# A change to a kernel

A Trainium2 kernel in raw Bass. Each change is traced through the code before it is run; then its result is given, and at the end why.

## The inputs

From the reference program:

~~~python
kernel_name = 'mk_flamingo_gated_d2_seqx_r4_f7f04f'
~~~

The reference program's inputs, by name, type and shape:

~~~text
x: float32 [1, 2048, 256]
ctx_1024: float32 [1, 1601, 256]
mask_BxS2_bf1: bool [1, 1601]
g_xattn: float32 [2]
g_ffn: float32 [2]
L0_xattn_gm: float32 [256]
L0_xattn_bm: float32 [256]
L0_xattn_gl: float32 [256]
L0_xattn_bl: float32 [256]
L0_xattn_Wq: float32 [256, 1024]
L0_xattn_Wk: float32 [256, 1024]
L0_xattn_Wv: float32 [256, 1024]
L0_xattn_Wo: float32 [1024, 256]
L0_ffn_W1: float32 [1024, 256]
L0_ffn_b1: float32 [1024]
L0_ffn_W2: float32 [256, 1024]
L0_ffn_b2: float32 [256]
L0_ffn_scale: float32 []
L1_xattn_Wq: float32 [256, 256]
L1_xattn_bq: float32 [256]
L1_xattn_Wk: float32 [256, 256]
L1_xattn_bk: float32 [256]
L1_xattn_Wv: float32 [256, 256]
L1_xattn_bv: float32 [256]
L1_xattn_Wo: float32 [256, 256]
L1_xattn_bo: float32 [256]
L1_ffn_wqkv: float32 [2, 256, 1536]
L1_ffn_q_scale: float32 [2, 64]
L1_ffn_k_scale: float32 [2, 64]
L1_ffn_wo: float32 [2, 512, 256]
L1_ffn_ln_g: float32 [2, 256]
L1_ffn_ln_b: float32 [2, 256]
L1_ffn_w1: float32 [2, 256, 1364]
L1_ffn_b1: float32 [2, 1364]
L1_ffn_w2: float32 [2, 682, 256]
L1_ffn_b2: float32 [2, 256]
~~~

## The kernel

This version passes the check below. Parts that the changes do not touch are left out, as marked.

~~~python
import numpy as np
import concourse.bass as bass
from concourse import mybir
from contextlib import ExitStack
fp32 = mybir.dt.float32
fp16 = mybir.dt.float16
bf16 = mybir.dt.bfloat16
int32 = mybir.dt.int32
ALU = mybir.AluOpType
ACT = mybir.ActivationFunctionType
AX = mybir.AxisListType
P = 128
S, D = 2048, 256
# ... lines 14 to 28 left out
LEAD = 2
ds = bass.ds
FF_SCALE = 32.0
def scaled_hi(engine, hi, x):
    return engine.tensor_scalar(hi, x, FF_SCALE, None, ALU.mult)
def scaled_lo(engine, lo, x, hi):
    return engine.scalar_tensor_tensor(out=lo, in0=x, scalar=FF_SCALE, in1=hi, op0=ALU.mult, op1=ALU.subtract)
def take_hi(engine, hi, x):
    return engine.tensor_copy(hi, x)
def take_lo(engine, lo, x, hi):
    return engine.tensor_tensor(lo, x, hi, ALU.subtract)
# ... lines 40 to 44 left out
def chunk_loop(engine, chunks, lead, body):
    lead(0, 0)
    with engine.Fori(0, chunks // 2 - 1) as cc:
# ... lines 48 to 51 left out
class Memory:
    def __init__(self, nc, ctx):
        self.nc, self.ctx, self.sems, self.free = nc, ctx, {}, []
        self.X = self.sbuf("X", [P, ST, D])
        self.ident = self.sbuf("ident", [P, P])
        self.gate = self.sbuf("gate", [P, 4])
        self.mean = self.sbuf("mean", [P, ST])
        self.rstd = self.sbuf("rstd", [P, ST])
        self.spare = self.sbuf("spare", [P, 2, 1024])
        self.PS = ctx.enter_context(nc.psum_tensor("PS", [P, 8, BANK], fp32))
    def sbuf(self, name, shape, dtype=fp32):
        return self.ctx.enter_context(self.nc.sbuf_tensor(name, shape, dtype))
    def sem(self, name):
        self.sems[name] = self.free.pop() if self.free else self.ctx.enter_context(self.nc.semaphore(name))
        return self.sems[name]
    def give_back(self, prefix, sp):
        ended = [self.sems.pop(name) for name in list(self.sems) if name.startswith(prefix)]
        for sem in ended:
# ... lines 70 to 74 left out
        sb = lambda n, s, d=fp32: own.enter_context(nc.sbuf_tensor(f"{name}_{n}", s, d))
# ... lines 76 to 165 left out
def score_maxima_dve(nc, m, dve, spans, partial, negated, at, row, scored, reduced, base_s, base_r):
    with dve.Fori(0, ST) as t:
        for s, (c0, n) in enumerate(spans):
# ... lines 169 to 182 left out
class LoraStart:
    PAIRED, GROUPS = 8, 3
    def __init__(self, nc, m, w1_d, scale_d, ident_d):
# ... lines 186 to 191 stand in the diff
            m.sem(f"b_{n}") for n in ("w1_in", "small_in", "pairs_in", "scaled"))
        self.scale_ready, self.first_done, self.first_hi, self.first_split = (
            m.sem(f"b_{n}") for n in ("scale_ready", "first", "first_hi", "first_split"))
        self.SMALL_IN, self.PAIRS_IN = (self.GROUPS + 1) * 16, 2 * self.GROUPS * 16
    def load_small(self, sp):
        n = self.PAIRED
        sp.dma_start(self.scale[:], self.scale_d.partition_broadcast(P)).then_inc(self.small_in, 16)
        for g in range(self.GROUPS):
# ... lines 200 to 213 stand in the diff
        kv_hi, kv_lo = sb("kv_hi", [P, DK, KEYS], fp16), sb("kv_lo", [P, DK, KEYS], fp16)
        aff = sb("aff", [P, 4, DK])
        valid, valid_w = sb("valid", [P, KT]), sb("valid_w", [P, KT])
        aux_k, aux_q = sb("aux_k", [P, KEYS], fp16), sb("aux_q", [P, S], fp16)
        gate_raw = sb("gate_raw", [P, 4])
        mask_in, valid_in = sb("mask", [P, CTX], mybir.dt.uint8), sb("valid_in", [P, CT], mybir.dt.uint8)
        K_hi, K_lo = ([sb(f"K_{part}{e}", [P, KEYS], fp16) for e in range(2)] for part in ("hi", "lo"))
        Q_hi, Q_lo = ([sb(f"Q_{part}{e}", [P, S], fp16) for e in range(2)] for part in ("hi", "lo"))
# ... lines 222 to 226 left out
        w_hi, w_lo = ([sb(f"w{n}_{part}", [P, DK, P], fp16) for n in "qkv"] for part in ("hi", "lo"))
        W_SCALE = 64.0
        wo = sb("wo", [P, D])
        wo_hi, wo_lo = sb("wo_hi", [P, D], fp16), sb("wo_lo", [P, D], fp16)
        heads_hi, heads_lo = sb("heads_hi", [P, S], fp16), sb("heads_lo", [P, S], fp16)
# ... lines 232 to 235 left out
        squares = [[sb(f"squares{j}{i}", [P, BANK], bf16) for i in range(4)] for j in range(2)]
        head_ones = sb("head_ones", [P, 32], bf16)
        peaks, top, bound = sb("peaks", [P, 3]), sb("top", [1, 3]), sb("bound", [1, 1])
# ... lines 239 to 245 stand in the diff
        means = [(sb("ctx_mean", [P, CT]), sb("ctx_rstd", [P, CT])), (m.mean, m.rstd)]
        ctx_tile = lambda t: probs[t // 4][:, t % 4 * D:(t % 4 + 1) * D]
# ... lines 248 to 280 left out
        w_hi_done, w_split = m.sem("a_w_hi"), m.sem("a_w_split")
# ... lines 282 to 314 left out
        def pairs(engine, pair):
            for i in range(PAIRS):
                pair(i, i % 2, i == 0, i == PAIRS - 1)
        with nc.Block() as block:
            @block.sync
            def _(sp):
                def load_w(i):
                    if i:
                        sp.wait_ge(w_split, i * 3)
# ... lines 324 to 346 left out
                lora.load_small(sp)
                for i in range(PAIRS - 1):
                    load_w(i + 1)
# ... lines 350 to 356 stand in the diff
                nc.gpsimd.memset(ones[:], 1.0)
                nc.gpsimd.memset(head_ones[:], 0.0).then_inc(ones_done, 1)
                pool.wait_ge(ones_done, 1)
                for h in range(2):
                    nc.gpsimd.memset(head_ones[64 * h:64 * h + 64, h:h + 1], 1.0).then_inc(ones_done, 1)
                def split_wo(i):
# ... lines 363 to 369 left out
                    take_lo(nc.gpsimd, wo_lo[:], wo[:], wo_hi[:]).then_inc(wo_split, 1)
                def split_heads(i, c):
# ... lines 372 to 375 left out
                    take_lo(nc.gpsimd, heads_lo[:, cols], heads_outT[:, cols], heads_hi[:, cols]).then_inc(heads_split, 1)
# ... lines 377 to 382 left out
            def _(pe):
                def project(i, u, bank):
                    if u == 0:
                        pe.wait_ge(w_split, (i + 1) * 3)
                    products = [(w_lo, kv_hi), (w_hi, kv_lo), (w_hi, kv_hi)]
                    if u < NORMS:
                        c0, n = kcols[u] if u < NKU else (LAT0 + (u - NKU) * BANK, BANK)
                        for j, (w, kv) in enumerate(products):
# ... lines 391 to 393 left out
                    else:
                        t0 = (u - NORMS) * 4
                        for t in range(t0, min(t0 + 4, KT)):
                            for j, (w, kv) in enumerate(products):
# ... lines 398 to 421 left out
                def score(i, n, e, guarded):
# ... lines 423 to 429 left out
                    for j, (k, q) in enumerate(products):
# ... lines 431 to 468 left out
                def maxima(i, e):
                    pe.wait_ge(max_cleared, i + 1)
                    for h in range(2):
                        rows = slice(64 * h, 64 * h + 64)
                        base = (i * 2 + h) * MAX_REDUCED
                        for t in range(ST):
                            queries = slice(t * P, (t + 1) * P)
                            for s, (c0, n) in enumerate(spans):
                                pe.wait_ge(max_reduced, base + (t * len(spans) + s))
                                for b in range(-(-n // BANK)):
                                    k0, w = c0 + b * BANK, min(BANK, n - b * BANK)
                                    for j, (q, k) in enumerate(((Q_hi[e], K_hi[e]), (Q_hi[e], K_lo[e]),
# ... lines 481 to 545 left out
                def turn_group(G):
                    pe.wait_ge(ln_staged, G + 1)
                    if G >= 2:
                        pe.wait_ge(ln_moved, G - 1)
                    for k in range(DK):
                        for j in range(len(GROUPS[G][1])):
                            last = nc.tensor.transpose(m.PS[:, LN_BANK + 2 * (G % 2) + k, j * P:(j + 1) * P],
                                                       staged[G % 2][:, j * D + k * P:j * D + (k + 1) * P], m.ident[:])
                    last.then_inc(ln_turned, 1)
# ... lines 555 to 568 left out
                turn_group(0)
                turn_group(1)
                first_units([0])
                turn_group(2)
                first_units([1])
                turn_group(3)
                first_units([2, 12])
                turn_group(4)
                first_units([13])
                turn_group(5)
                first_units([14, 3])
                turn_group(6)
                first_units([4])
                turn_group(7)
# ... lines 583 to 593 left out
                pairs(pe, pair)
                total(PAIRS - 1, CHUNKS - 1)
                for u, bank in enumerate(LAST_MIX_BANKS):
# ... lines 597 to 602 left out
            def _(act):
                def move_group(G):
                    act.wait_ge(ln_turned, G + 1)
                    if G >= 2:
                        act.wait_ge(ln_split, G - 1)
                    kind, tiles, c0 = GROUPS[G]
                    n = len(tiles) * P
                    for k in range(DK):
                        for out in (turned_kv(G, k)[:, 0:n], kv_hi[:, k, c0:c0 + n]):
                            last = nc.scalar.activation(out, m.PS[:, LN_BANK + 2 * (G % 2) + k, 0:n], ACT.Identity,
                                                        scale=aff[:, 2 * kind, k:k + 1], bias=aff[:, 2 * kind + 1, k:k + 1])
                    last.then_inc(ln_moved, 1)
# ... lines 615 to 670 left out
                move_group(0)
                move_group(1)
# ... lines 673 to 675 left out
                move_group(2)
                take_first([1])
                move_group(3)
                take_first([2])
                move_group(4)
                move_group(5)
                take_first([3])
                move_group(6)
                take_first([4])
                move_group(7)
# ... lines 686 to 689 left out
                pairs(act, pair)
# ... lines 691 to 693 left out
                    nc.scalar.activation(heads_hi[:, cols], heads_outT[:, cols], ACT.Copy).then_inc(last_hi, 1)
                nc.scalar.preload_act_table(ACT.Sqrt)
                act.wait_ge(lora.w1_in, 16)
# ... lines 697 to 702 stand in the diff
                def chain(ins):
                    steps[0] += 1
                    ins.then_inc(ln_step, 1)
# ... lines 706 to 739 left out
                def stage(G):
                    if G >= 2:
                        dve.wait_ge(ln_turned, G - 1)
                    kind, tiles, _ = GROUPS[G]
                    mean, rstd = means[kind]
                    for j, t in enumerate(tiles):
                        x = m.X[:, t, :] if kind else ctx_tile(t)
                        last = nc.vector.tensor_scalar(staged[G % 2][:, j * D:(j + 1) * D], x, mean[:, t:t + 1], rstd[:, t:t + 1],
                                                       ALU.subtract, ALU.mult)
                    last.then_inc(ln_staged, 1)
# ... lines 750 to 760 left out
                def split_weight(i, j):
# ... lines 762 to 764 left out
                    if j % 2 == 0:
                        nc.vector.tensor_scalar(w_hi[w][:], wqkv[w][:], W_SCALE, None, ALU.mult).then_inc(w_hi_done, 1)
                        return
                    dve.wait_ge(w_hi_done, i * 3 + w + 1)
                    nc.vector.scalar_tensor_tensor(out=w_lo[w][:], in0=wqkv[w][:], scalar=W_SCALE, in1=w_hi[w][:],
                                                   op0=ALU.mult, op1=ALU.subtract).then_inc(w_split, 1)
# ... lines 771 to 815 left out
                def invert(i, c, j):
                    if j < PARTS:
                        dve.wait_ge(totalled, i * CHUNKS + (c + 1))
                        part = slice(j * P, (j + 1) * P)
                        nc.vector.reciprocal(inverse[:, part], m.PS[:, TOTAL, part]).then_inc(inverted, 1)
# ... lines 821 to 839 left out
                def scale_half(j):
                    part = slice(j * 2 * P, (j + 1) * 2 * P)
# ... lines 842 to 845 left out
                    nc.vector.tensor_tensor(heads, heads, inverse[:, part], ALU.mult).then_inc(heads_done, 1)
                    dve.wait_ge(last_hi, j + 1)
                    take_lo(nc.vector, heads_lo[:, cols], heads, heads_hi[:, cols]).then_inc(last_split, 1)
# ... lines 849 to 915 left out
                stage(0)
                stage(1)
# ... lines 918 to 922 left out
                stage(2)
# ... lines 924 to 929 left out
                stage(3)
                invert_second()
                stage(4)
# ... lines 933 to 939 left out
                stage(5)
                take_first([2, 12])
                split_group(4)
                stage(6)
# ... lines 944 to 946 left out
                stage(7)
# ... lines 948 to 965 left out
                dve.wait_ge(lora.small_in, lora.SMALL_IN)
                nc.vector.tensor_scalar(lora.scale[:], lora.scale[:], FF_SCALE, None, ALU.mult).then_inc(lora.scale_ready, 1)
                dve.wait_ge(bounded, 1)
                pairs(dve, pair)
# ... lines 970 to 990 left out
                def norm_first():
                    dve.wait_ge(root_done, 4)
                    chain(nc.vector.reciprocal(m.rstd[:, 0:4], head_work[:, 7, :]))
                    nc.vector.tensor_scalar(first[:], m.X[:, 0, :], m.mean[:, 0:1], m.rstd[:, 0:1],
                                            ALU.subtract, ALU.mult).then_inc(lora.first_done, 1)
                    dve.wait_ge(lora.first_done, 1)
                    take_hi(nc.vector, first_parts[:, 0, :], first[:]).then_inc(lora.first_hi, 1)
                    dve.wait_ge(lora.first_hi, 1)
                    take_lo(nc.vector, first_parts[:, 1, :], first[:], first_parts[:, 0, :]).then_inc(lora.first_split, 1)
                for u, bank in enumerate(LAST_MIX_BANKS):
# ... lines 1001 to 1007 stand in the diff
def lora_ffn(nc, m, lora, b1_d, w2_d, b2_d, prefetch):
    CH = S // BANK
    ROWS = lora.GROUPS * lora.PAIRED
    UPDATES = (0, 2, 1, 3, 4, 5, 6, 7)
    with ExitStack() as own:
        sb = lambda n, s, d=fp32: own.enter_context(nc.sbuf_tensor(f"b_{n}", s, d))
        W1T, W2T = lora.W1T, sb("W2T", [P, HT, D])
        b1, b2, scale, pairs = sb("b1", [P, HT]), sb("b2", [P, 2, D]), lora.scale, lora.pairs
# ... lines 1016 to 1019 left out
        blocks1, blocks2 = sb("blocks1", [ROWS, 4, D], fp16), sb("blocks2", [ROWS, 4, 4, D // 4], fp16)
        hidden = [sb(f"hidden{i}", [P, BANK]) for i in range(4)]
        hidden_hi, hidden_lo = ([sb(f"hidden_{part}{i}", [P, HT, BANK], fp16) for i in range(2)] for part in ("hi", "lo"))
# ... lines 1023 to 1028 stand in the diff
        blocked, outer, updated = (m.sem(f"b_{n}") for n in ("blocked", "outer", "updated"))
        up, acted, down, biased, added = (m.sem(f"b_{n}") for n in ("up", "acted", "down", "biased", "added"))
        w_hi, w_split, y_hi, y_split, hid_hi, hidden_split = (
            m.sem(f"b_{n}") for n in ("w_hi", "w_split", "y_hi", "y_split", "hid_hi", "hidden_split"))
        LN_BANKS, DOWN = (4, 6, 6, 6), 4
        with nc.Block() as block:
            @block.sync
            def _(sp):
                sp.dma_start(W2T[:], w2_d).then_inc(w2_in, 16)
# ... lines 1038 to 1041 left out
            @block.gpsimd
            def _(pool):
                for t in range(HT):
# ... lines 1045 to 1052 stand in the diff
                    pe.wait_ge(staged_done, g + 1)
                    if g == 2:
                        pe.wait_ge(updated, 8)
                    if g == 3:
                        pe.wait_ge(moved, 3)
                    for k in range(DK):
                        for j in range(4):
                            last = nc.tensor.transpose(m.PS[:, LN_BANKS[g] + k, j * P:(j + 1) * P],
                                                       staged[g % 2][:, j, k * P:(k + 1) * P], m.ident[:])
                    last.then_inc(turned, 1)
                def outer1():
                    pe.wait_ge(blocked, 1)
                    for u in UPDATES[0:4]:
                        k, i = u // 2, 2 * (u % 2)
                        nc.tensor.matmul(m.PS[:, u, :], pairs[:, 1, k * P:(k + 1) * P],
                                         blocks1[:, i:i + 2, :].rearrange("p i d -> p (i d)"), start=True, stop=True).then_inc(outer, 1)
                def outer2():
                    pe.wait_ge(blocked, 5)
                    pe.wait_ge(moved, 2)
                    for r in range(4):
                        for half in range(2):
                            last = nc.tensor.matmul(m.PS[:, 4 + r, half * D:(half + 1) * D], pairs[:, 1, half * P:(half + 1) * P],
                                                    blocks2[:, r].rearrange("p i a -> p (i a)"), start=True, stop=True)
                        last.then_inc(outer, 1)
                def raise_tiles(c, tiles):
                    pe.wait_ge(y_split, c + 1)
                    for t in tiles:
                        pe.wait_ge(w_split, t + 1)
                        if c == 0 and t < 4:
                            pe.wait_ge(updated, UPDATES.index(t) + 1)
                        if c * HT + t >= 4:
                            pe.wait_ge(acted, c * HT + (t - 3))
                        for k in range(DK):
                            cols, tokens = slice(t * P, (t + 1) * P), slice(c * BANK, (c + 1) * BANK)
                            last = split_matmul(nc, m.PS[:, t % 4, :], (W1_hi[:, k, cols], W1_lo[:, k, cols]),
# ... lines 1088 to 1094 stand in the diff
                            pe.wait_ge(biased, c * 2)
                        for t in range(2):
                            tokens = slice((2 * u + t) * P, (2 * u + t + 1) * P)
                            for h in range(HT):
                                last = split_matmul(nc, m.PS[:, DOWN + u, t * D:(t + 1) * D],
# ... lines 1100 to 1119 stand in the diff
                    act.wait_ge(turned, g + 1)
                    if g >= 2:
                        act.wait_ge(y_split, g - 1)
                    for k in range(DK):
                        last = nc.scalar.activation(yT[g % 2][:, k, :], m.PS[:, LN_BANKS[g] + k, :], ACT.Copy)
                    last.then_inc(moved, 1)
                def take_w1_hi(j):
# ... lines 1127 to 1129 left out
                    nc.scalar.activation(W1_hi[:, k, cols], W1T[:, k, cols], ACT.Copy).then_inc(w_hi, 1)
                def gelus(c, tiles):
                    for t in tiles:
                        n = c * HT + t
                        act.wait_ge(up, n + 1)
                        if n >= 4:
# ... lines 1136 to 1144 stand in the diff
                nc.scalar.activation(W2T[:], W2T[:], ACT.Copy, scale=FF_SCALE).then_inc(scaled, 1)
                act.wait_ge(root_wanted, 1)
                nc.scalar.activation(work[:, 7, :], work[:, 6, :], ACT.Sqrt).then_inc(root_done, 1)
                nc.scalar.preload_act_table(ACT.Gelu)
                act.wait_ge(loaded, 32)
                gelus(0, range(LEAD))
                move_group(1)
                gelus(0, range(LEAD, HT // 2))
                act.wait_ge(updated, 8)
                nc.scalar.activation(W2_hi[:], W2T[:], ACT.Copy).then_inc(w_hi, 1)
# ... lines 1155 to 1162 stand in the diff
            def _(dve):
                steps = [0]
                def chain(ins):
# ... lines 1166 to 1186 left out
                def stage(g):
                    if g >= 2:
                        dve.wait_ge(turned, g - 1)
                    for j in range(4):
                        t = g * 4 + j
                        last = nc.vector.tensor_scalar(staged[g % 2][:, j, :], m.X[:, t, :], m.mean[:, t:t + 1],
                                                       m.rstd[:, t:t + 1], ALU.subtract, ALU.mult)
                    last.then_inc(staged_done, 1)
                def place_blocks1():
                    dve.wait_ge(lora.pairs_in, lora.PAIRS_IN)
                    nc.vector.tensor_tensor(blocks1[:], pairs[:, 0:1, :].to_broadcast([ROWS, 4, D]),
                                            lora.mask[:, 0:4].unsqueeze(2).to_broadcast([ROWS, 4, D]),
                                            ALU.mult).then_inc(blocked, 1)
                def place_blocks2():
                    for r in range(4):
                        nc.vector.tensor_tensor(
                            blocks2[:, r], pairs[:, 0:1, :].rearrange("p o (a r) -> p o r a", r=4)[:, :, r, :].to_broadcast([ROWS, 4, D // 4]),
                            lora.mask[:, 4:8].unsqueeze(2).to_broadcast([ROWS, 4, D // 4]), ALU.mult).then_inc(blocked, 1)
                def update(places):
                    for j in places:
                        u = UPDATES[j]
                        dve.wait_ge(outer, j + 1)
                        w = (W1T[:, u // 2, (u % 2) * BANK:(u % 2 + 1) * BANK] if u < 4 else
                             W2T[:, 2 * (u - 4):2 * (u - 4) + 2, :].rearrange("p t o -> p (t o)"))
                        nc.vector.scalar_tensor_tensor(out=w, in0=m.PS[:, u, :], scalar=scale[:], in1=w,
                                                       op0=ALU.mult, op1=ALU.add).then_inc(updated, 1)
                def split_tokens(c):
                    tokens = slice(c * BANK, (c + 1) * BANK)
                    dve.wait_ge(moved, c + 1)
                    take_hi(nc.vector, yT_hi[:, :, tokens], yT[c % 2][:]).then_inc(y_hi, 1)
                    dve.wait_ge(y_hi, c + 1)
                    take_lo(nc.vector, yT_lo[:, :, tokens], yT[c % 2][:], yT_hi[:, :, tokens]).then_inc(y_split, 1)
                def split_tiles(c, tiles):
                    for t in tiles:
                        n = c * HT + t
# ... lines 1222 to 1226 left out
                        take_lo(nc.vector, hidden_lo[c % 2][:, t, :], hidden[t % 4][:],
                                hidden_hi[c % 2][:, t, :]).then_inc(hidden_split, 1)
                def output(c):
# ... lines 1230 to 1235 left out
                                                       op1=ALU.add).then_inc(biased, 1)
                    for u in range(2):
                        dve.wait_ge(biased, c * 2 + (u + 1))
# ... lines 1239 to 1246 stand in the diff
                split_tokens(0)
                update(range(2, 4))
                statistics()
                place_blocks2()
                invert_root()
                stage(1)
                split_tiles(0, range(LEAD))
                dve.wait_ge(scaled, 2)
# ... lines 1255 to 1270 stand in the diff
CH_HEADS, CH_D = 16, 16
GROUP = 4
LH, LD = 8, 64
INNER = LH * LD
class ProjectionWeights:
    SIGNALS = ("w_in", "qkv_scaled", "qkv_hi", "qkv_split")
    PIECES = [(k, slice(c * BANK, (c + 1) * BANK)) for c in range(3) for k in range(DK)]
    def __init__(self, nc, m, sources):
        self.nc, self.sources = nc, sources
        self.hi, self.lo = m.sbuf("qkv_hi", [P, DK, 3 * INNER], fp16), m.sbuf("qkv_lo", [P, DK, 3 * INNER], fp16)
# ... lines 1281 to 1283 left out
    def split(self, pool, raw, l):
# ... lines 1285 to 1289 left out
        for i, (k, cols) in enumerate(self.PIECES):
            pool.wait_ge(s["qkv_scaled"], l * n + i + 1)
            take_hi(nc.gpsimd, self.hi[:, k, cols], raw[:, k, cols]).then_inc(s["qkv_hi"], 1)
        for i, (k, cols) in enumerate(self.PIECES):
            pool.wait_ge(s["qkv_hi"], l * n + i + 1)
            take_lo(nc.gpsimd, self.lo[:, k, cols], raw[:, k, cols], self.hi[:, k, cols]).then_inc(s["qkv_split"], 1)
def add_projected(nc, m, name, src, w, bias, gate):
    with ExitStack() as own:
        sb = lambda n, s, d=fp32: own.enter_context(nc.sbuf_tensor(f"{name}_{n}", s, d))
# ... lines 1299 to 1373 left out
class ContextInputs:
    def __init__(self, nc, m, own, sources):
        sb = lambda n, s: own.enter_context(nc.sbuf_tensor(f"c_{n}", s, fp32))
# ... lines 1377 to 1381 left out
    def load(self, sp):
        ctxT_d, wq_d, wk_d, wv_d, bqk_d, bv_d = self.sources
        sp.dma_start(self.cT[:].rearrange("p (k n) -> p k n", k=DK), ctxT_d).then_inc(self.loaded, 16)
        for i, w_d in enumerate((wq_d, wk_d, wv_d)):
# ... lines 1386 to 1388 left out
def narrow_attention(nc, m, ci, rows_d, wo_d, bo_d, q_parts, k_parts, pw):
    SCALE = CH_D ** -0.5
    with ExitStack() as own:
        sb = lambda n, s, d=fp32: own.enter_context(nc.sbuf_tensor(f"c_{n}", s, d))
# ... lines 1393 to 1395 left out
        with ExitStack() as inner:
# ... lines 1397 to 1399 left out
            Kop = [si(f"Kop{i}", [P, CTX], fp16) for i in range(2)]
            Qop = [si(f"Qop{i}", [P, S], fp16) for i in range(2)]
            MAX_ROWS, OPERANDS = (32, 96), 12 * 16
            rows_in, ops_in = m.sem("c_rows_in"), [m.sem(f"c_ops_in{i}") for i in range(2)]
            def load_k(sp, h):
                row = 16 * (h % 8)
                for r, part in ((0, 0), (16, 1), (48, 0)):
                    for half in range(2):
                        sp.dma_start(Kop[h % 2][64 * half + r:64 * half + r + 16, :],
                                     k_parts[part][row:row + 16, h // 8, :]).then_inc(ops_in[h % 2], 16)
            def load_q(sp, h):
                row = 16 * (h % 8)
                for r, part in ((0, 0), (16, 0), (48, 1)):
                    for half in range(2):
                        sp.dma_start(Qop[h % 2][64 * half + r:64 * half + r + 16, :],
                                     q_parts[part][row:row + 16, h // 8, :]).then_inc(ops_in[h % 2], 16)
            with ExitStack() as proj:
                sp_ = lambda n, s, d=fp32: proj.enter_context(nc.sbuf_tensor(f"c_{n}", s, d))
                cT, w, bqk, bv = ci.cT[:].rearrange("p (k n) -> p k n", k=DK), ci.w, ci.bqk, ci.bv
                hi = [sp_("qh", [P, 2, S], fp16), sp_("kh", [P, 2, CTX], fp16)]
                lo = [sp_("ql", [P, 2, S], fp16), sp_("kl", [P, 2, CTX], fp16)]
# ... lines 1421 to 1440 left out
                with nc.Block() as block:
                    @block.sync
                    def _(sp):
# ... lines 1444 to 1449 left out
                        for qk, n_done in ((1, NK), (0, NU)):
                            sp.wait_ge(low_done, n_done)
                            parts, kept = (k_parts, kept_k) if qk else (q_parts, kept_q)
                            sp.dma_start(parts[0], hi[qk][:]).then_inc(kept, 16)
                            sp.dma_start(parts[1], lo[qk][:]).then_inc(kept, 16)
# ... lines 1455 to 1470 left out
                    def _(pe):
# ... lines 1472 to 1484 left out
                        def turn_group(g):
                            pe.wait_ge(staged_done, g + 1)
                            if g >= 2:
                                pe.wait_ge(x_moved, g - 1)
                            for k in range(DK):
                                for j in range(4):
                                    last = nc.tensor.transpose(m.PS[:, TURN_BANK + 2 * (g % 2) + k, j * P:(j + 1) * P],
                                                               staged[g % 2][:, j, k * P:(k + 1) * P], m.ident[:])
                            last.then_inc(x_turned, 1)
# ... lines 1494 to 1521 left out
                        turn_group(0)
                        project(range(NK - 2, NK))
                        turn_group(1)
                        for g in range(4):
                            project(range(NK + 2 * g, NK + 2 * g + 2))
                            if g + 2 < 4:
                                turn_group(g + 2)
# ... lines 1529 to 1538 left out
                    def _(act):
# ... lines 1540 to 1550 left out
                        def move_group(g):
                            act.wait_ge(x_turned, g + 1)
                            for k in range(DK):
                                last = nc.scalar.activation(xT[:, k, g * BANK:(g + 1) * BANK],
                                                            m.PS[:, TURN_BANK + 2 * (g % 2) + k, :], ACT.Copy)
                            last.then_inc(x_moved, 1)
# ... lines 1557 to 1563 left out
                        move_group(0)
                        take(range(NK - 2, NK))
                        move_group(1)
                        for g in range(4):
                            take(range(NK + 2 * g, NK + 2 * g + 2))
                            if g + 2 < 4:
                                move_group(g + 2)
                    @block.vector
                    def _(dve):
# ... lines 1573 to 1600 left out
                        def stage(g):
                            if g >= 2:
                                dve.wait_ge(x_turned, g - 1)
                            for j in range(4):
                                t = g * 4 + j
                                last = nc.vector.tensor_scalar(staged[g % 2][:, j, :], m.X[:, t, :], m.mean[:, t:t + 1],
                                                               m.rstd[:, t:t + 1], ALU.subtract, ALU.mult)
                            last.then_inc(staged_done, 1)
# ... lines 1609 to 1612 left out
                        stage(0)
                        low(range(3, NK - 2))
                        stage(1)
                        low(range(NK - 2, NK))
                        nc.vector.tensor_scalar(bqk[:, 0, :], bqk[:, 0, :], SCALE, None, ALU.mult).then_inc(bq_scaled, 1)
                        stage(2)
                        dve.wait_ge(bq_scaled, 1)
                        low(range(NK, NK + 2))
                        stage(3)
# ... lines 1622 to 1831 left out
class LayerWeights:
    def __init__(self, sb):
        self.tables, self.scales = sb("tables", [P, 2, ST, 2, LD]), sb("scales", [P, 2, 2, LD])
        self.masks, self.wo = sb("masks", [P, 2, 2 * P]), sb("wo", [P, 4, D])
        self.w1_hi, self.w1_lo = sb("w1_hi", [P, DK, 2, GT, P], fp16), sb("w1_lo", [P, DK, 2, GT, P], fp16)
        self.w2_hi, self.w2_lo = sb("w2_hi", [P, GT, D], fp16), sb("w2_lo", [P, GT, D], fp16)
# ... lines 1838 to 1844 left out
def load_ffn(sp, wm, w, l, s):
    for dst, src in ((wm.b1, w["b1"]), (wm.b2, w["b2"].partition_broadcast(P)), (wm.aff, w["aff"])):
        sp.dma_start(dst[:], src).then_inc(s["ffn_in"], 16)
    for part in range(W1_PARTS + W2_PARTS):
        if part >= RAW:
            sp.wait_ge(s["w_split"], l * (W1_PARTS + W2_PARTS) + part - RAW + 1)
        raw = wm.raw[part % RAW]
        if part < W1_PARTS:
            dst, src = raw[:].rearrange("p (k a n) -> p k a n", k=DK, a=2), w["w1"][:, :, :, part, :]
        else:
            t = 2 * (part - W1_PARTS)
            dst, src = raw[:].rearrange("p (t n) -> p t n", t=2), w["w2"][:, t:t + 2, :]
        sp.dma_start(dst, src).then_inc(s[f"raw{part % RAW}_in"], 16)
def windowed_attention(nc, m, name, Z, tn, pw, wm, w, l, s):
    base = l * ST
    with ExitStack() as own:
        sb = lambda n, sh, d=fp32: own.enter_context(nc.sbuf_tensor(f"{name}_{n}", sh, d))
# ... lines 1862 to 1864 left out
        zw_hi, zw_lo = ([sb(f"zw_{part}{i}", [P, DK, P], fp16) for i in range(Z_RING)] for part in ("hi", "lo"))
# ... lines 1866 to 1882 left out
        def after(engine, sem, count):
            if count > 0:
                engine.wait_ge(s[sem], count)
        with nc.Block() as block:
# ... lines 1887 to 1890 left out
            def _(pe):
                def score(w):
# ... lines 1893 to 1901 left out
                    for c in range(4):
                        for e in range(2):
# ... lines 1904 to 1909 left out
                            else:
                                for j, sl in enumerate((last_slot, slot)):
# ... lines 1912 to 2130 left out
            def _(dve):
# ... lines 2132 to 2198 left out
                def split_weights(part):
                    n = l * (W1_PARTS + W2_PARTS) + part + 1
                    dve.wait_ge(s[f"raw{part % RAW}_in"], 16 * (l * ((W1_PARTS + W2_PARTS) // RAW) + part // RAW + 1))
                    if part < W1_PARTS:
                        raw = wm.raw[part % RAW][:].rearrange("p (k a n) -> p k a n", k=DK, a=2)
                        hi, lo = wm.w1_hi[:, :, :, part, :], wm.w1_lo[:, :, :, part, :]
                    else:
                        t = 2 * (part - W1_PARTS)
                        raw = wm.raw[part % RAW][:].rearrange("p (t n) -> p t n", t=2)
                        hi, lo = wm.w2_hi[:, t:t + 2, :], wm.w2_lo[:, t:t + 2, :]
                    scaled_hi(nc.vector, hi, raw).then_inc(s["w_hi"], 1)
                    dve.wait_ge(s["w_hi"], n)
                    scaled_lo(nc.vector, lo, raw, hi).then_inc(s["w_split"], 1)
# ... lines 2212 to 2221 left out
                for w in range(ST + 1):
# ... lines 2223 to 2252 left out
                    if w == ST - 1:
                        tn.stage(dve, l, 0)
# ... lines 2255 to 2259 left out
            def _(pool):
# ... lines 2261 to 2273 left out
                def split_input(w):
# ... lines 2275 to 2280 left out
                    take_lo(nc.gpsimd, lo[:], x, hi[:]).then_inc(s["in_split"], 1)
# ... lines 2282 to 2327 left out
FFN_SIGNALS = LN_PARTS + ("up", "acted", "gated", "hid_hi", "hidden_split", "down", "biased", "f_added", "ffn_in", "raw0_in",
                          "raw1_in", "raw2_in", "w_hi", "w_split", "b1_scaled")
CH = S // BANK
DOWN_BANK = 4
class ShiftedNorm:
    SHIFT_BANKS, H_BANKS = (0, 1, 6, 6), (0, 6, 6, 6)
    def __init__(self, nc, m, sb, Z, shift, wm, s):
# ... lines 2335 to 2339 left out
        self.hT_hi, self.hT_lo = ([sb(f"hT_{part}{i}", [P, DK, BANK], fp16) for i in range(2)] for part in ("hi", "lo"))
        self.steps = 0
    def after(self, engine, sem, count):
        if count > 0:
            engine.wait_ge(self.s[sem], count)
# ... lines 2345 to 2356 left out
        first = 1 if c == 0 else 0
# ... lines 2358 to 2408 left out
    def stage(self, dve, l, c):
        nc = self.nc
        dve.wait_ge(self.s["root_done"], l * CH + c + 1)
        self.chain(dve, nc.vector.reciprocal(self.rstd[:], self.work[:, 7, :]))
        for j in range(4):
            x = self.shifted[c % 2][:, j, :]
            last = nc.vector.tensor_scalar(x, x, self.mean[:, j:j + 1], self.rstd[:, j:j + 1], ALU.subtract, ALU.mult)
        last.then_inc(self.s["staged"], 1)
    def split_h(self, dve, l, c):
# ... lines 2418 to 2422 left out
        take_lo(nc.vector, self.hT_lo[c % 2][:], self.hT[:], self.hT_hi[c % 2][:]).then_inc(self.s["h_split"], 1)
def shifted_ffn(nc, m, name, Z, tn, pw, wm, tables, after_it, l, s, out_d=None):
    base = l * CH
    with ExitStack() as own:
        sb = lambda n, sh, d=fp32: own.enter_context(nc.sbuf_tensor(f"{name}_{n}", sh, d))
# ... lines 2428 to 2431 left out
        hidden_hi, hidden_lo = ([sb(f"hidden_{part}{i}", [P, GT, BANK], fp16) for i in range(2)] for part in ("hi", "lo"))
        gelus = [sb(f"gelu{i}", [P, BANK]) for i in range(2)]
# ... lines 2434 to 2440 left out
        def after(engine, sem, count):
            if count > 0:
                engine.wait_ge(s[sem], count)
        with nc.Block() as block:
# ... lines 2445 to 2462 left out
            def _(pe):
                def raise_tiles(c, tiles):
                    pe.wait_ge(s["h_split"], base + c + 1)
                    for t in tiles:
                        pe.wait_ge(s["w_split"], l * (W1_PARTS + W2_PARTS) + t + 1)
# ... lines 2468 to 2474 left out
                def lower(c):
                    pe.wait_ge(s["w_split"], (l + 1) * (W1_PARTS + W2_PARTS))
                    for u in range(2):
                        pe.wait_ge(s["hidden_split"], (base + c + 1) * GT)
                        after(pe, "biased", (base + c) * 2)
                        for t in range(2):
                            tokens = slice((2 * u + t) * P, (2 * u + t + 1) * P)
                            for h in range(GT):
                                last = split_matmul(nc, m.PS[:, DOWN_BANK + u, t * D:(t + 1) * D],
                                                    (hidden_hi[c % 2][:, h, tokens], hidden_lo[c % 2][:, h, tokens]),
                                                    (w2_hi[:, h, :], w2_lo[:, h, :]), h == 0, h == GT - 1)
                        last.then_inc(s["down"], 1)
                raise_tiles(0, range(LEAD))
                for c in range(CH):
                    raise_tiles(c, range(LEAD, GT - 2))
# ... lines 2490 to 2492 left out
                    if c + 1 < CH:
                        raise_tiles(c + 1, range(LEAD))
                    if c + 2 < CH:
                        tn.shift_half(pe, l, c + 2)
                    lower(c)
# ... lines 2498 to 2500 left out
            def _(act):
                def gelu(c, t):
                    act.wait_ge(s["up"], (base + c) * (2 * GT) + 2 * t + 1)
                    after(act, "gated", (base + c) * GT + t - 1)
                    nc.scalar.activation(gelus[t % 2][:], m.PS[:, 2 * (t % 2) + 1, :], ACT.Gelu,
                                         bias=b1[:, 1, t:t + 1], scale=1 / FF_SCALE).then_inc(s["acted"], 1)
                tn.root(act, l, 1)
                for t in range(LEAD):
                    gelu(0, t)
                for c in range(CH):
                    for t in range(LEAD, GT - 2):
# ... lines 2512 to 2516 left out
                    if c + 1 < CH:
                        for t in range(LEAD):
# ... lines 2519 to 2524 left out
            def _(dve):
                def gate(c, t):
# ... lines 2527 to 2530 left out
                    nc.vector.scalar_tensor_tensor(out=hidden[t % 2][:], in0=m.PS[:, 2 * (t % 2), :], scalar=b1[:, 0, t:t + 1],
                                                   in1=gelus[t % 2][:], op0=ALU.add, op1=ALU.mult).then_inc(s["gated"], 1)
# ... lines 2533 to 2537 left out
                    take_lo(nc.vector, hidden_lo[c % 2][:, t, :], hidden[t % 2][:],
# ... lines 2539 to 2599 left out
        sb = lambda n, sh, d=fp32: own.enter_context(nc.sbuf_tensor(f"d_{n}", sh, d))
# ... lines 2601 to 2633 left out
def flamingo_blocks(nc, d):
    q_parts = [nc.dram_tensor(f"q_part{i}", (P, DK, S), fp16, kind="Internal").ap() for i in range(2)]
    k_parts = [nc.dram_tensor(f"k_part{i}", (P, DK, CTX), fp16, kind="Internal").ap() for i in range(2)]
    layers = [{n: d[f"l1f_{n}{l}"] for n in LAYER_INPUTS} for l in range(DEPTH)]
    with ExitStack() as ctx:
        m = Memory(nc, ctx)
        lora = LoraStart(nc, m, d["l0f_w1"], d["l0f_scale"], d["ident"])
# ... lines 2641 to 2717 left out
~~~

## The check

Each version is built for the chip and then run in the instruction-level simulator with its race detector on. The run must end, and the outputs must be finite and agree with the reference within bounds. A version can fail by a data race, a semaphore race, a deadlock, NaN or inf, wrong values, a read of memory that it has not written, or a refusal by the build. The simulator fills memory that was never written with NaN and refuses most reads of bytes that still belong to an earlier tile.

## Change 1, to the kernel above

~~~diff
--- before.py
+++ after.py
@@ -186,6 +186,7 @@
         self.nc, self.w1_d, self.scale_d, self.ident_d = nc, w1_d, scale_d, ident_d
         rows = self.GROUPS * self.PAIRED
         self.W1T = m.spare[:]
+        self.parts = m.sbuf("lora_parts", [P, 2, D], fp16)
         self.pairs = m.sbuf("lora_pairs", [rows, 2, D], fp16)
         self.mask, self.scale = m.sbuf("lora_mask", [rows, 8]), m.sbuf("lora_scale", [P, 1])
         self.w1_in, self.small_in, self.pairs_in, self.scaled = (
@@ -200,14 +201,12 @@
             sp.dma_start(self.mask[g * n:(g + 1) * n, :], self.ident_d[0:n, 0:8]).then_inc(self.small_in, 16)
     def load_weight(self, sp):
         sp.dma_start(self.W1T, self.w1_d).then_inc(self.w1_in, 16)
-    def lay_pairs(self, sp, parts):
+    def lay_pairs(self, engine, o):
         n = self.PAIRED
-        sp.wait_ge(self.first_split, 1)
-        for g, chosen in enumerate(((0, 1), (1, 0), (0, 0))):
-            for o, part in enumerate(chosen):
-                sp.dma_start(self.pairs[g * n:(g + 1) * n, o, :],
-                             parts[1 + o:1 + o + 2 * n:2, part, :]).then_inc(self.pairs_in, 16)
-        sp.wait_ge(self.pairs_in, self.PAIRS_IN)
+        engine.wait_ge(self.first_split, 1)
+        for g, part in enumerate(((0, 1, 0), (1, 0, 0))[o]):
+            engine.dma_start(self.pairs[g * n:(g + 1) * n, o, :],
+                             self.parts[1 + o:1 + o + 2 * n:2, part, :]).then_inc(self.pairs_in, 16)
 def context_attention(nc, m, lora, x_d, ident_d, gates_d, ctx_d, mask_d, valid_d, aux_k_d, aux_q_d, affines_d, wq_d, wk_d, wv_d, wo_d):
     with ExitStack() as own:
         sb = lambda n, s, d=fp32: own.enter_context(nc.sbuf_tensor(f"a_{n}", s, d))
@@ -239,7 +238,7 @@
         passed = sb("passed", [1, 2])
         spans = [(0, 4 * BANK), (4 * BANK, KEYS - 4 * BANK)]
         partial, negated = sb("partial", [P, len(spans), 2, ST]), sb("negated", [P, ST])
-        first, first_parts = sb("first", [P, D]), sb("first_parts", [P, 2, D], fp16)
+        first, first_parts = sb("first", [P, D]), lora.parts
         head_stats, head_work = sb("head_stats", [P, 4, 6]), sb("head_work", [P, 8, 4])
         stats = [sb(f"stats{i}", [P, n, 6]) for i, n in enumerate((CT, ST))]
         work = [sb(f"work{i}", [P, 8, n]) for i, n in enumerate((CT, ST))]
@@ -350,7 +349,7 @@
                     load_wo(i)
                 load_wo(PAIRS - 1)
                 lora.load_weight(sp)
-                lora.lay_pairs(sp, first_parts)
+                lora.lay_pairs(sp, 0)
             @block.gpsimd
             def _(pool):
                 nc.gpsimd.memset(ctx_tile(CT - 1), 0.0).then_inc(tail_cleared, 1)
@@ -697,6 +696,7 @@
                 nc.scalar.activation(lora.W1T, lora.W1T, ACT.Copy, scale=FF_SCALE).then_inc(lora.scaled, 1)
                 act.wait_ge(root_wanted, 4)
                 nc.scalar.activation(head_work[:, 7, :], head_work[:, 6, :], ACT.Sqrt).then_inc(root_done, 1)
+                lora.lay_pairs(nc.scalar, 1)
             @block.vector
             def _(dve):
                 steps = [0]
@@ -1001,7 +1001,7 @@
                     add(PAIRS - 1, u, bank)
                     if u == 1:
                         measure_first()
-                    if u == 3:
+                    if u == 2:
                         norm_first()
 H = 1024
 HT = H // P
@@ -1023,6 +1023,7 @@
         W1_hi, W2_hi, yT_hi = sb("W1_hi", [P, DK, H], fp16), sb("W2_hi", [P, HT, D], fp16), sb("yT_hi", [P, DK, S], fp16)
         W1_lo, W2_lo, yT_lo = sb("W1_lo", [P, DK, H], fp16), sb("W2_lo", [P, HT, D], fp16), sb("yT_lo", [P, DK, S], fp16)
         out_b = [sb(f"out{i}", [P, BANK]) for i in range(2)]
+        w2_split = m.sem("b_w2_split")
         w2_in, loaded, scaled = m.sem("b_w2_in"), m.sem("b_loaded"), lora.scaled
         stats_done, ln_step, root_wanted, root_done = (m.sem(f"b_{n}") for n in ("stats", "ln_step", "root_wanted", "root_done"))
         staged_done, turned, moved = (m.sem(f"b_{n}") for n in ("staged", "turned", "moved"))
@@ -1045,8 +1046,6 @@
                     cols = slice(t * P, (t + 1) * P)
                     pool.wait_ge(w_hi, 2 if t < HT // 2 else 4)
                     take_lo(nc.gpsimd, W1_lo[:, :, cols], W1T[:, :, cols], W1_hi[:, :, cols]).then_inc(w_split, 1)
-                pool.wait_ge(w_hi, 5)
-                take_lo(nc.gpsimd, W2_lo[:], W2T[:], W2_hi[:]).then_inc(w_split, 1)
             @block.tensor
             def _(pe):
                 def turn_group(g):
@@ -1088,7 +1087,7 @@
                                                 (yT_hi[:, k, tokens], yT_lo[:, k, tokens]), k == 0, k == DK - 1)
                         last.then_inc(up, 1)
                 def lower(c):
-                    pe.wait_ge(w_split, HT + 1)
+                    pe.wait_ge(w2_split, 1)
                     for u in range(2):
                         pe.wait_ge(hidden_split, (c + 1) * HT)
                         if c:
@@ -1100,20 +1099,20 @@
                                                     (hidden_hi[c % 2][:, h, tokens], hidden_lo[c % 2][:, h, tokens]),
                                                     (W2_hi[:, h, :], W2_lo[:, h, :]), h == 0, h == HT - 1)
                         last.then_inc(down, 1)
+                turn_group(0)
                 outer1()
-                turn_group(0)
                 raise_tiles(0, range(HT // 2))
                 turn_group(1)
                 outer2()
                 for c in range(CH):
                     raise_tiles(c, range(LEAD if c else HT // 2, HT))
+                    if c == 1:
+                        turn_group(3)
                     if c + 1 < CH:
                         raise_tiles(c + 1, range(LEAD))
+                    lower(c)
                     if c == 0:
                         turn_group(2)
-                    lower(c)
-                    if c == 0:
-                        turn_group(3)
             @block.scalar
             def _(act):
                 def move_group(g):
@@ -1136,9 +1135,9 @@
                             act.wait_ge(hidden_split, n - 3)
                         nc.scalar.activation(hidden[t % 4][:], m.PS[:, t % 4, :], ACT.Gelu, bias=b1[:, t:t + 1],
                                              scale=1 / FF_SCALE).then_inc(acted, 1)
+                move_group(0)
                 take_w1_hi(0)
                 take_w1_hi(1)
-                move_group(0)
                 take_w1_hi(2)
                 take_w1_hi(3)
                 act.wait_ge(w2_in, 16)
@@ -1155,8 +1154,8 @@
                 gelus(0, range(HT // 2, HT))
                 gelus(1, range(LEAD))
                 move_group(2)
+                gelus(1, range(LEAD, HT))
                 move_group(3)
-                gelus(1, range(LEAD, HT))
                 for c in range(2, CH):
                     gelus(c, range(HT))
             @block.vector
@@ -1239,8 +1238,8 @@
                         x = m.X[:, c * 4 + 2 * u:c * 4 + 2 * u + 2, :].rearrange("p t d -> p (t d)")
                         nc.vector.scalar_tensor_tensor(out=x, in0=out_b[u][:], scalar=m.gate[:, 2:3], in1=x,
                                                        op0=ALU.mult, op1=ALU.add).then_inc(added, 1)
+                stage(0)
                 place_blocks1()
-                stage(0)
                 dve.wait_ge(scaled, 1)
                 dve.wait_ge(lora.scale_ready, 1)
                 update(range(2))
@@ -1255,16 +1254,19 @@
                 split_tokens(1)
                 update(range(4, 8))
                 split_tiles(0, range(LEAD, HT // 2))
-                stage(2)
+                dve.wait_ge(w_hi, 5)
+                take_lo(nc.vector, W2_lo[:], W2T[:], W2_hi[:]).then_inc(w2_split, 1)
                 split_tiles(0, range(HT // 2, HT))
                 split_tiles(1, range(LEAD))
+                stage(2)
                 stage(3)
-                split_tokens(2)
                 dve.wait_ge(loaded, 32)
                 output(0)
-                split_tokens(3)
+                split_tokens(2)
                 for c in range(1, CH):
                     split_tiles(c, range(LEAD, HT))
+                    if c == 1:
+                        split_tokens(3)
                     if c + 1 < CH:
                         split_tiles(c + 1, range(LEAD))
                     output(c)
~~~

### Trace

1. The diff, in order.
 - LoraStart gains `self.parts`, [P, 2, D] fp16, from `m.sbuf`.
 - `lay_pairs(engine, o)` issues three DMAs per call and loses its closing wait on `pairs_in`.
 - `first_parts` becomes `lora.parts`.
 - Sync calls `lay_pairs` with o=0, and ScalarE calls it with o=1 after its last Sqrt.
 - `norm_first` moves from u=3 to u=2.
 - Semaphore `b_w2_split` is new.
 - The W2_lo write moves from GpSimd to VectorE, and `lower` waits on the new semaphore.
 - PE: turn 0 goes before outer1, turn 2 after `lower(0)`, turn 3 after `raise_tiles(1, 2..8)`.
 - ACT: move 0 goes first, move 3 after `gelus(1, 2..8)`.
 - VectorE: `stage`, `split_tokens` and `output` are reordered.

2. Does `lay_pairs` still lay the same rows? The old tuple for g=0,1,2 was (0,1), (1,0), (0,0). For o=0 that gives 0,1,0 and for o=1 it gives 1,0,0, which is what the new tuple holds. The partition slices are unchanged: 1+o with step 2, eight rows. Each call adds 3*16 = 48, so the two add up to 96, and `PAIRS_IN` is 2*3*16 = 96.

3. Who now waits for these DMAs? `place_blocks1` has `dve.wait_ge(lora.pairs_in, lora.PAIRS_IN)`. Two queues raise one semaphore, and the Trainium skill warns that an intermediate value says nothing about which transfer landed. The only printed wait asks for the full total of all six, so no partial mix can meet it. PE reads `pairs[:, 1]` after `blocked` 1, so it is behind the same wait. `place_blocks2` follows on VectorE.

4. Can a DMA outlive its buffers, now that sync leaves the block without waiting? Source `parts` and destination `pairs` both come from `m.sbuf`, so they outlast the `own` stack of context_attention. New `b_` buffers cannot alias them. `first` stays in `own`, but only VectorE reads it. Nobody prints a later write to `parts`.

5. Is `parts` written before the read under its new name? VectorE writes part 0 with `first_hi`, then part 1 with `first_split`, waiting for `first_hi` between them. Both DMA issuers wait for `first_split` 1. ScalarE issues its wait after the Sqrt that raises `root_done`, which `norm_first` needs, so no cycle arises. A plain copy from the ACT queue is HWDGE and legal.

6. Is u=2 early enough to break `norm_first`? Its inputs are `head_work[:, 7]`, mean 0:1 and X tile 0. `measure_first` runs at u=1, and `root_done` 4 still guards `head_work[:, 7]`. The body of `add` is left out, but the measurement already used those tiles at u=1. The ACT instructions before the Sqrt include the `last_hi` copies, which need `heads_done` from `scale_half`. The printed loop body has only add, measure and norm; where `scale_half` is called is left out, and nothing printed puts it at u=3.

7. Start of lora_ffn. VectorE `stage(0)` gives staged 1. PE `turn_group(0)` waits for it and writes banks 4,5. ACT `move_group(0)` waits turned 1 and gives moved 1. VectorE `place_blocks1` gives blocked 1, and outer1 fills banks 0,2,1,3, disjoint from 4,5. `update(0..2)` needs scaled 1 and outer 2, then `split_tokens(0)` needs moved 1, which ACT has already issued. `stage(0)` reads rstd 0:4 from the previous block, as `norm_first` left it.

8. W2_lo on VectorE. It waits w_hi 5. ACT alone raises `w_hi`: four from `take_w1_hi`, the fifth from W2_hi after `updated` 8. VectorE issued `update(4..8)` before this wait. ACT reaches W2_hi after `gelus(0, 2..4)`, which need up 4; PE gives that in `raise_tiles(0, 0..4)` without any `acted` wait. W2T and W2_hi are thus complete: the chain updated 8, w_hi 5 covers VectorE's own earlier writes too, which the Trainium skill says program order alone does not make safe.

9. What did `w_split` 9 guard? `lower` needed W2_lo and also the reads of banks 4,5 by `update` u=4,5. `w2_split` 1 follows both through step 8. GpSimd still raises `w_split` to 8, enough for `raise_tiles` with t+1 <= 8. Its wait on w_hi 4 is unchanged. W2_lo is read only by `lower` among printed lines.

10. Does `turn_group(2)` after `lower(0)` lock? `lower(0)` needs hidden_split 8, from `split_tiles(0, 4..8)` on VectorE, after W2_lo. Those need acted 8, from ACT after W2_hi. PE has already issued `raise_tiles(1, 0..2)`, needing y_split 2 and acted 5,6. ACT gives acted 10 before `move_group(2)`. VectorE splits n=8,9, stages group 2 (turned 1) giving staged 3, then stages group 3 (turned 2) into slot 1 giving staged 4. PE turns group 2 into banks 6,7 after updated 8: turned 3. ACT moves it after y_split 1: moved 3.

11. Middle trip. VectorE `output(0)` depends on `lower(0)`, which PE issued before turn 2. `split_tokens(2)` takes moved 3, giving y_split 3. ACT `gelus(1, 2..8)` at n=14,15 needs hidden_split 11,12, which are VectorE's n=10,11 and follow `split_tokens(2)`. PE raises n=15 after acted 12. No engine waits behind its own product.

12. `turn_group(3)` waits staged 4 and moved 3, so banks 6,7 have been read. It precedes `raise_tiles(2, 0..2)`. ACT `move_group(3)` follows acted 16, with turned 4 and y_split 2, so yT[1] is free. VectorE `split_tokens(3)` comes after `split_tiles(1, 2..8)` with moved 4, giving y_split 4. PE `raise_tiles(2)` needs y_split 3 and acted 13; `lower(1)` needs hidden_split 16 and biased 2, both provided. In the last trip `raise_tiles(3)` needs y_split 4, present since trip 1.

13. X hazards: `output(0)` changes tiles 0 to 3, while `stage(2)` and `stage(3)` read tiles 8 to 15, earlier on the same engine. The counter in `split_tokens` is y_hi c+1, and calls stay in order 0,1,2,3.

14. Space: `parts` takes 2*256*2 = 1024 bytes per partition, previously in `own` and now in every phase. The total cannot be formed from the printed lines. One more semaphore comes from the pool; the clearing code is left out.

15. No fault follows from the printed lines. The riskiest access is the `blocks1` read of `pairs` fed by two unwaited queues, closed by `dve.wait_ge(lora.pairs_in, lora.PAIRS_IN)` at exactly 96. The residual doubt is the kilobyte carried through later phases. The forecast is a pass.

Verdict before the run: it passes the check (chance of passing: 83 in 100).

### Result

The version passed the check.

## Why change 1 passed

A near version failed with a semaphore race:

~~~text
SemaphoreRace: DVE (I-67060) increments semaphore 191:b_w_split from 8 to 9 and is not ordered after PE (I-66199)'s wait for it >= 5, which can be met by Pool (I-66122) (incremented it to 5) and also by this update: on hardware the wait may pass after either.
~~~

From that version to this one:

~~~diff
--- before.py
+++ after.py
@@ -1024,4 +1024,5 @@
         W1_lo, W2_lo, yT_lo = sb("W1_lo", [P, DK, H], fp16), sb("W2_lo", [P, HT, D], fp16), sb("yT_lo", [P, DK, S], fp16)
         out_b = [sb(f"out{i}", [P, BANK]) for i in range(2)]
+        w2_split = m.sem("b_w2_split")
         w2_in, loaded, scaled = m.sem("b_w2_in"), m.sem("b_loaded"), lora.scaled
         stats_done, ln_step, root_wanted, root_done = (m.sem(f"b_{n}") for n in ("stats", "ln_step", "root_wanted", "root_done"))
@@ -1087,5 +1088,5 @@
                         last.then_inc(up, 1)
                 def lower(c):
-                    pe.wait_ge(w_split, HT + 1)
+                    pe.wait_ge(w2_split, 1)
                     for u in range(2):
                         pe.wait_ge(hidden_split, (c + 1) * HT)
@@ -1255,5 +1256,5 @@
                 split_tiles(0, range(LEAD, HT // 2))
                 dve.wait_ge(w_hi, 5)
-                take_lo(nc.vector, W2_lo[:], W2T[:], W2_hi[:]).then_inc(w_split, 1)
+                take_lo(nc.vector, W2_lo[:], W2T[:], W2_hi[:]).then_inc(w2_split, 1)
                 split_tiles(0, range(HT // 2, HT))
                 split_tiles(1, range(LEAD))
~~~

The easiest place to break was the move of the `W2_lo` write from GpSimd to VectorE. GpSimd raises `w_split` once per `W1_lo` tile, up to 8, and PE waits in `raise_tiles` with `pe.wait_ge(w_split, t + 1)`.

VectorE's write waits for `dve.wait_ge(w_hi, 5)`. Those five increments come from ScalarE. The fifth follows `gelus` for tiles 0 to 3, so it implies that GpSimd has finished four `W1_lo` tiles, but it says nothing about tiles 4 to 7.

The near version put VectorE's increment on `w_split`. Its message names PE's wait for >= 5, the wait for t = 4, as one that Pool or DVE can meet. With Pool at 4, the DVE increment would let PE read `W1_lo` tile 4 before it is written. In the simulated run DVE went from 8 to 9, so the checker reports a missing order, not an early read.

This version gives the write its own counter: `.then_inc(w2_split, 1)`, met only by `pe.wait_ge(w2_split, 1)` in `lower`. `w_split` again has GpSimd as its one source. The deciding rule comes from the message: an increment that could meet a wait but is not counted by it must be ordered after that wait or after the increments that it counted. Before the change both increments sat on GpSimd, with the `W2_lo` one issued last.

On a chip. No chip run of this version is shown, and a pass in the simulator leaves that open.

The trace in hindsight. The forecast was right. Steps 8 and 9 decide it: they find ScalarE as the only source of `w_hi`, `w_split` ending at 8 from GpSimd, and `w2_split` guarding `lower`. They never say why a second name was needed: a VectorE increment on `w_split` could meet PE's wait for 5. That main risk was therefore passed without being tested.



Step 6 leaned on left-out lines of `add` and `measure_first`, and steps 9 and 14 noted what was not printed. The pass settles for this check that the early `norm_first` works and that the extra 1024 bytes and the new semaphore fit.

To carry over. When a write moves to another engine, check whether its increment shares a semaphore with the old engine: if the moved increment is ordered neither after a lower wait on that semaphore nor after the increments which that wait counts, the wait can be met by the wrong one, even when the total is unchanged.
